# A change to a kernel

A Trainium2 kernel in raw Bass. Each change is traced through the code before it is run; then its result is given, and at the end why.

## The inputs

From the reference program:

~~~python
kernel_name = 'mk_gnn_resnorm_d2_gnn_r64_e0b596'
~~~

The reference program's inputs, by name, type and shape:

~~~text
x: float32 [100000, 32]
src: int32 [25000]
dst: int32 [25000]
edge_attr_16: float32 [25000, 16]
L0_gnn_drone_feat: float32 [64, 16]
L0_gnn_node_W: float32 [64, 32]
L0_gnn_node_b: float32 [64]
L0_gnn_drone_W: float32 [64, 16]
L0_gnn_drone_b: float32 [64]
L0_gnn_convW0: float32 [256, 64]
L0_gnn_att_src0: float32 [4, 64]
L0_gnn_att_dst0: float32 [4, 64]
L0_gnn_convb0: float32 [64]
L0_gnn_ln_g0: float32 [64]
L0_gnn_ln_b0: float32 [64]
L0_gnn_convW1: float32 [256, 64]
L0_gnn_att_src1: float32 [4, 64]
L0_gnn_att_dst1: float32 [4, 64]
L0_gnn_convb1: float32 [64]
L0_gnn_ln_g1: float32 [64]
L0_gnn_ln_b1: float32 [64]
L0_gnn_out_W: float32 [32, 64]
L0_gnn_out_b: float32 [32]
L1_gnn_W_bond: float32 [16, 1024]
L1_gnn_b_bond: float32 [1024]
L1_gnn_W_ih: float32 [96, 32]
L1_gnn_W_hh: float32 [96, 32]
L1_gnn_b_ih: float32 [96]
L1_gnn_b_hh: float32 [96]
~~~

## The kernel

This version passes the check below. Parts that the changes do not touch are left out, as marked.

~~~python
import numpy as np
import concourse.bass as bass
from concourse import mybir
from contextlib import ExitStack
F32 = mybir.dt.float32
I32 = mybir.dt.int32
ALU = mybir.AluOpType
ACT = mybir.ActivationFunctionType
AX = mybir.AxisListType
P = 128
N_NODES, N_EDGES = 100000, 25000
XF, HF, HEADS, BONDF, STEPS = 32, 64, 4, 16, 4
T = -(-N_EDGES // P)
EP = P * T
DB = -(-N_NODES // (16 * P))
NP = DB * 16 * P
NROWS = NP + EP
BT = 28
# ... lines 19 to 29 left out
K_ID, K_C64, K_C32, K_LT = (i * P for i in range(4))
K_J2, K_J4 = 4 * P, 4 * P + 2
# ... lines 32 to 37 left out
W_IH = W_XW[1] + 512
W_HH = W_IH + 3 * P
W_COL = W_HH + 3 * P
(C_NODEB, C_DRONEB, C_OUTB, C_BIHR, C_BIHZ, C_BIHN, C_BHHR, C_BHHZ, C_BHHN) = range(9)
C_CONVB, C_G, C_B = [9, 12], [10, 13], [11, 14]
# ... lines 43 to 55 left out
D_BC = [D_C0 + 1, D_C0 + 2]
D_OBC, D_EPS, D_BR, D_BZ, D_NBZ = D_C0 + 3, D_C0 + 4, D_C0 + 5, D_C0 + 6, D_C0 + 7
D_END = D_C0 + 8
def build(nc, x, src, dst, attr, consts, weights, prep, bondw, sel, out):
    ctx = ExitStack()
    with ctx:
# ... lines 62 to 83 left out
        r2 = sb("r2", T * HF)
        r3 = sb("r3", 2 * QB * 512)
        stage = sb("stage", 2 * BT * HF)
        l12 = sb("l12", 12 * T)
# ... lines 88 to 90 left out
        ps = ctx.enter_context(nc.psum_tensor("ps", [P, 8, 512], F32))
        def k(c, n=P):
            return kc[:, c:c + n]
        ident = k(K_ID)
        def col(c):
            return wt[:, W_COL + c:W_COL + c + 1]
        def dcol(c):
            return dv[:, c:c + 1]
# ... lines 99 to 102 left out
        ns_f, nl_f, pm, sm, last, ns_neg, nl_neg, pm_neg, sm_neg = (carve(T) for _ in range(9))
# ... lines 104 to 113 left out
        def barrier(eng, who, clear=()):
# ... lines 115 to 123 left out
        def phase_sems(phase, names):
            return [nc.alloc_semaphore(name=f"{phase}_{n}") for n in names.split()]
# ... lines 126 to 314 left out
        def lay(region, n):
            off[0] += n
            return region[:, off[0] - n:off[0]]
        xr, xt_b = [lay(r2, 512) for _ in range(2)], [lay(r2, 512) for _ in range(2)]
        hb, h1b, zc, sq, tn = ([lay(r2, 1024) for _ in range(2)] for _ in range(5))
# ... lines 320 to 325 left out
        x1_blk = x1_tab[0:NP, :].rearrange("(b p n) f -> b p (n f)", p=P, n=16)
        out_blk = out[0:NP, :].rearrange("(b p n) f -> b p (n f)", p=P, n=16)
        def blk(ap, b):
            return ap[bass.ds(b, 1)].rearrange("o p f -> (o p) f")
        def pairs(eng, first, n, body):
            if n - first > 1:
                with eng.Fori(first // 2, n // 2) as i:
                    body(2 * i, i, 2)
            if n % 2:
                body(n - 1, n // 2, 1)
# ... lines 336 to 339 left out
        def dense_sp(sp, first, n):
            def load(b, s):
                sp.dma_start(xr[s], blk(x_blk, b)).then_inc(dn[s], 16)
            def store(b, s):
                sp.wait_ge(dn_t1e, b + s + 3)
                sp.dma_start(blk(h1_blk, b + s), h1o[s]).then_inc(dn_st, 16)
                sp.wait_ge(dn_xe, b + s + 3)
                sp.dma_start(blk(x1_blk, b + s), x1o[s]).then_inc(dn_st, 16)
                sp.wait_ge(dn_st, 32 * b + 32 * s + 32)
                sp.sem_inc(dn_free, 1)
# ... lines 350 to 479 left out
        def dense_dve(dve, first, n, between=None):
# ... lines 481 to 564 left out
        def carry_dve(dve, ends, kk, row, op0, op1, first, reverse=False):
# ... lines 566 to 606 left out
        def gat_logits(l):
# ... lines 608 to 612 left out
            def sp_(sp):
                def load(b, slot):
                    if l == 0:
                        sp.dma_start(stg[slot].rearrange("p (d c) -> p d c", d=2),
                                     r1[:].rearrange("p (d c) -> p d c", d=2)[:, :, bass.ds(b * SB, SB)])\
                            .then_inc(s_in[slot], 16)
                    else:
                        sp.dma_start(stg[slot], r2[:, bass.ds(b * (BT * HF), BT * HF)])\
                            .then_inc(s_in[slot], 16)
                        sp.dma_start(ht[slot][:, :, :, 1, :],
                                     blk(h1d_dram, b).rearrange("p (q h c) -> p q h c", q=QB, h=2)
                                     ).then_inc(s_inh[slot], 16)
                def body(b, half, slot, ahead=True):
                    if ahead:
                        sp.wait_ge(s_l12, b + 1)
                        sp.sem_inc(s_off, 1)
                        sp.wait_ge((x_in, h1_in)[l], b + 2)
                        load(b + 1, 1 - slot)
                    sp.wait_ge(s_ht, QB * b + QB + ahead_ht)
                    sp.dma_start(blk(ht_dram[l], b), ht_flat[slot]).then_inc(s_st, 16)
                    if l == 0:
                        sp.dma_start(blk(xt_dram, b), xtb[slot]).then_inc(s_st, 16)
                    sp.wait_ge(s_st, (32 - 16 * l) * b + (32 - 16 * l))
                    sp.sem_inc(s_free, 1)
# ... lines 637 to 701 left out
        def softmax_dve(dve, l):
# ... lines 703 to 714 left out
            e, sf, mf, mr, t0, t1, tot = nar
# ... lines 716 to 743 left out
            dve.sem_inc(sx_act, 1)
# ... lines 745 to 767 left out
        def softmax_act(act, l):
            e, sf, mf, mr, t0, t1, tot = nar
# ... lines 770 to 782 left out
        def gat_values(l):
            sems = phase_sems(f"v{l}", "in0 in1 mm pr fd y")
# ... lines 785 to 788 left out
            def sp_(sp):
                def load(b, slot):
                    sp.dma_start(ht_flat[slot], blk(ht_dram[l], b)).then_inc(s_in[slot], 16)
                def body(b, half, slot):
                    sp.wait_ge(s_y, PB * b + 1)
                    load(b + 1, 1 - slot)
# ... lines 795 to 800 left out
                def body(b, half, slot):
                    pe.wait_ge(s_in[slot], 16 * half + 16)
                    for j in range(PB):
                        pe.wait_ge(s_pr, PB * b + j + 1)
                        for d in range(2):
                            m = mm(ps[:, 2 * (j % 2) + d, :], ht[slot][:, j // 2, j % 2, d, :],
                                   wt[:, W_XW[l]:W_XW[l] + 512], start=True, stop=True)
                        m.then_inc(s_mm, 1)
                loop(pe, EB, body)
            def dve_(dve):
                v = nc.vector
                def finish(b, j):
# ... lines 813 to 816 left out
                    v.tensor_reduce(y64[:, :, bass.ds(b * BT + 2 * j, 2)].rearrange("p f t -> p t f"),
                                    fold[g].rearrange("p (t h f) -> p t f h", t=2, h=HEADS),
                                    AX.X, ALU.add).then_inc(s_y, 1)
# ... lines 820 to 832 left out
                dve.sem_inc(s_pr, 2)
# ... lines 834 to 837 left out
        def tile_flags(dve, flag):
            nc.vector.tensor_copy(steps.rearrange("p (i t) -> p i t", t=T),
                                  flag.unsqueeze(1).broadcast_to([P, 16, T])).then_inc(sc, 1)
# ... lines 841 to 854 left out
        def gat_post(l):
            sems = phase_sems(f"p{l}", "in0 in1 sel tmp row tr st z zc sq v sd rs rt re r tn rl hn to oe free dma")
# ... lines 857 to 867 left out
            def sp_(sp):
                def load(b, slot):
                    if l == 0:
                        sp.dma_start(res[slot].rearrange("p (q h c) -> p q h c", q=QB, h=2),
                                     blk(ht_dram[0], b).rearrange("p (q h d c) -> p q h d c", q=QB, h=2, d=2)
                                     [:, :, :, 1, :]).then_inc(s_in[slot], 16)
                    else:
                        sp.dma_start(res[slot], blk(h1d_dram, b)).then_inc(s_in[slot], 16)
                        sp.dma_start(xin[slot].rearrange("p (q c) -> p q c", q=QB),
                                     blk(xt_dram, b).rearrange("p (q d c) -> p q d c", q=QB, d=2)
                                     [:, :, 1, :]).then_inc(s_in[slot], 16)
                def body(b, half, slot, ahead=True):
                    if ahead:
                        sp.wait_ge(s_oe, NU * b + 2)
                        load(b + 1, 1 - slot)
                    if l == 0:
                        sp.wait_ge(s_hn, NU * b + NU)
                        sp.dma_start(blk(h1d_dram, b), hout[slot]).then_inc(s_dma, 16)
                        sp.wait_ge(s_dma, 16 * b + 16)
                        sp.sem_inc(s_free, 1)
                if l == 0:
                    sp.sem_inc(s_free, 2)
                for part, c in zip(psel, (0, 1024)):
                    sp.dma_start(part, sel[0:8, c:c + part.shape[1]]).then_inc(s_sel, 16)
# ... lines 892 to 896 left out
            def pe_(pe):
                mm, tr = nc.tensor.matmul, nc.tensor.transpose
                def body(b, half, slot):
                    pe.wait_ge(s_row, b + 1)
                    for i, couple in couples:
                        w = NU * b + i
                        def stats(kk):
                            for g, q0, nq in couple:
                                pe.wait_ge(s_sq, per * w + 2 * kk + g + 1)
                                for j in range((2 - kk) * nq):
                                    c = 2 + 2 * kk
                                    m = mm(ps[:, 4 + g, c * j:c * (j + 1)], psq[g][:, j * P:(j + 1) * P],
                                           k((K_J2, K_J4)[kk], c), start=True, stop=True)
                                m.then_inc(s_v, 1)
                            for g, q0, nq in couple:
                                pe.wait_ge(s_rs, per * w + 2 * kk + g + 1)
                                tr(ps[0:4 * nq, 4 + g, P:2 * P], prs[g][:, 0:4 * nq], ident).then_inc(s_rt, 1)
# ... lines 914 to 920 left out
                        for g, q0, nq in couple:
                            pe.wait_ge(s_oe, w + g + 1)
                            for j in range(2 * nq):
                                c = (2 * q0 + j) * P
                                t = tr(ps[:, g, j * P:(j + 1) * P], stg[slot][:, c:c + P], ident)
# ... lines 926 to 931 left out
                        for g, q0, nq in couple:
                            pe.wait_ge(s_hn, w + g + 1)
                            ho = hout[slot][:, q0 * 256:(q0 + nq) * 256]
                            if l == 0:
                                for j in range(2 * nq):
                                    t = tr(ps[:, 6 + g, j * P:(j + 1) * P], ho[:, j * P:(j + 1) * P], ident)
                                t.then_inc(s_to, 1)
                            else:
# ... lines 940 to 942 left out
                                mm(ps[:, 6 + g, 0:m], k(K_C32), xin[slot][:, q0 * P:q0 * P + m],
# ... lines 944 to 948 left out
                        if l == 1:
                            stats(1)
                            for g, q0, nq in couple:
                                pe.wait_ge(s_tn, 2 * w + 2 + g + 1)
                                for j in range(nq):
                                    t = tr(ps[:, g, j * P:(j + 1) * P], ptn[g][:, j * P:(j + 1) * P], ident)
# ... lines 955 to 957 left out
            def act_(act):
                a = nc.scalar.activation
                def body(b, half, slot):
                    for i, couple in couples:
                        w = NU * b + i
                        def stats(kk):
                            for g, q0, nq in couple:
                                act.wait_ge(s_v, per * w + 2 * kk + g + 1)
                                a(prs[g][:, 0:4 * nq], ps[:, 4 + g, 0:4 * nq], ACT.Sqrt,
                                  bias=dcol(D_EPS)).then_inc(s_sd, 1)
                            for g, q0, nq in couple:
                                act.wait_ge(s_rt, per * w + 2 * kk + g + 1)
                                a(prt[g][0:4 * nq, :], ps[0:4 * nq, 4 + g, P:2 * P],
                                  ACT.Identity).then_inc(s_re, 1)
                        for g, q0, nq in couple:
                            act.wait_ge(s_tr, w + g + 1)
                            a(pst[g][:, 0:nq * 256], ps[:, g, 0:nq * 256], ACT.Identity).then_inc(s_st, 1)
                        for g, q0, nq in couple:
                            act.wait_ge(s_z, per * w + g + 1)
                            a(psq[g][:, 0:nq * 256], ps[:, 2 + g, 0:nq * 256], ACT.Square,
                              bias=dcol(D_BC[l])).then_inc(s_sq, 1)
                            a(pzc[g][:, 0:nq * 256], ps[:, 2 + g, 0:nq * 256], ACT.Identity,
                              bias=dcol(D_BC[l])).then_inc(s_zc, 1)
                        stats(0)
                        for g, q0, nq in couple:
                            act.wait_ge(s_tn, per * w + g + 1)
                            a(ptn[g][:, 0:nq * 256], ptn[g][:, 0:nq * 256], ACT.Relu, bias=col(C_B[l]),
                              scale=col(C_G[l])).then_inc(s_rl, 1)
                        if l == 1:
                            for g, q0, nq in couple:
                                m = nq * P
                                act.wait_ge(s_z, 2 * w + 2 + g + 1)
                                a(psq[g][:, 0:m], ps[:, 6 + g, 0:m], ACT.Square,
                                  bias=dcol(D_OBC)).then_inc(s_sq, 1)
                                a(pzc[g][:, 0:m], ps[:, 6 + g, 0:m], ACT.Identity,
                                  bias=dcol(D_OBC)).then_inc(s_zc, 1)
                            stats(1)
                loop(act, EB, body)
            def dve_(dve):
                v = nc.vector
                def sums(b, slot):
                    v.tensor_tensor(ptmp.rearrange("p (t f) -> p t f", f=HF),
                                    pm[:, bass.ds(b * BT, BT)].unsqueeze(2).broadcast_to([P, BT, HF]),
                                    carry[:, 0:HF].unsqueeze(1).broadcast_to([P, BT, HF]),
# ... lines 1002 to 1006 left out
                def body(b, half, slot):
# ... lines 1008 to 1011 left out
                    for i, couple in couples:
                        w = NU * b + i
                        def norm(kk):
                            for g, q0, nq in couple:
                                dve.wait_ge(s_sd, per * w + 2 * kk + g + 1)
                                v.reciprocal(prs[g][:, 0:4 * nq], prs[g][:, 0:4 * nq]).then_inc(s_rs, 1)
                            for g, q0, nq in couple:
                                n = nq * (256, P)[kk]
                                dve.wait_ge(s_r, per * w + 2 * kk + g + 1)
                                dve.wait_ge(s_zc, per * w + 2 * kk + g + 1)
                                v.tensor_tensor(ptn[g][:, 0:n], pzc[g][:, 0:n], ps[:, 4 + g, 0:n],
                                                ALU.mult).then_inc(s_tn, 1)
                        norm(0)
                        for g, q0, nq in couple:
                            dve.wait_ge(s_rl, w + g + 1)
                            v.tensor_tensor(hout[slot][:, q0 * 256:(q0 + nq) * 256],
                                            res[slot][:, q0 * 256:(q0 + nq) * 256],
                                            ptn[g][:, 0:nq * 256], ALU.add).then_inc(s_hn, 1)
                        if l == 1:
                            norm(1)
                        for g, q0, nq in couple:
                            dve.wait_ge(s_to, w + g + 1)
                            if l == 0:
                                v.tensor_copy(r2[:, bass.ds(b * (BT * HF) + q0 * 256, nq * 256)],
                                              ps[:, 6 + g, 0:nq * 256]).then_inc(s_oe, 1)
                            else:
                                v.tensor_copy(r2[:, bass.ds(b * (BT * XF) + q0 * P, nq * P)],
                                              ps[:, g, 0:nq * P]).then_inc(s_oe, 1)
                    dve.wait_ge(s_oe, NU * b + NU + 2)
                    dve.sem_inc(rows_ready, 1)
                dve.sem_inc(s_oe, 2)
# ... lines 1043 to 1198 stand in the diff
        hd = r3[:, 0:T * XF]
        y32 = r1[:, 0:T * XF].rearrange("p (f t) -> p f t", t=T)
        ag = r1[:, T * XF:2 * T * XF]
        uw = l12[:, 0:4 * 512]
        vb = l12[:, 2048:2048 + P]
        mi = [sem(f"mi_in{s}") for s in range(2)]
        mi_tr, mi_cp, ld_bond, ld_uw = sem("mi_tr"), sem("mi_cp"), sem("ld_bond"), sem("ld_uw")
        def init_sp(sp):
            def load(b, slot):
                sp.dma_start(stg[slot].rearrange("p (d c) -> p d c", d=2),
                             r1[:].rearrange("p (d c) -> p d c", d=2)[:, :, bass.ds(b * SB, SB)])\
                    .then_inc(mi[slot], 16)
            sp.dma_start(bondv, sort_s[1:EP + 1, 2:PAY].rearrange("(p t) c -> p t c", t=T)).then_inc(ld_bond, 16)
            sp.dma_start(l12[:, 0:2176], bondw).then_inc(ld_uw, 16)
            sp.wait_ge(got_x1, 2 * ALL)
            load(0, 0)
            with sp.Fori(0, EB // 2) as i:
                for s in range(2):
                    sp.wait_ge(mi_cp, 4 * i + 2 * s + 1)
                    load(2 * i + s + 1, 1 - s)
        def init_pe(pe):
            tr = nc.tensor.transpose
            def body(b, half, slot):
                pe.wait_ge(mi[slot], 16 * half + 16)
                pe.wait_ge(mi_cp, 2 * b + 1)
                for d in range(2):
                    for q in range(QB):
                        t = tr(ps[:, 2 * d + q // 4, (q % 4) * P:(q % 4 + 1) * P],
                               stg[slot][:, d * SB + q * P:d * SB + (q + 1) * P], ident)
                t.then_inc(mi_tr, 1)
            loop(pe, EB, body)
        def init_act(act):
            a = nc.scalar.activation
            def body(b, half, slot):
                act.wait_ge(mi_tr, b + 1)
                for o, d in ((hs, 0), (hd, 1)):
                    for p, (c, n) in enumerate(PARTS):
                        last_ = a(o[:, bass.ds(b * SB + c, n)], ps[:, 2 * d + p, 0:n], ACT.Identity)
                last_.then_inc(mi_cp, 2)
            act.sem_inc(mi_cp, 1)
            loop(act, EB, body)
        mg = [sem(f"mg_in{s}") for s in range(2)]
        mg_mm, mg_v, mg_pr, mg_rd, mg_y = (sem(f"mg_{n}") for n in ("mm", "v", "pr", "rd", "y"))
        hq = [stage[:, s * SB:(s + 1) * SB] for s in range(2)]
# ... lines 1243 to 1246 left out
        def msg_sp(sp):
            def load(b, slot):
                sp.dma_start(hq[slot], hd[:, bass.ds(b * SB, SB)]).then_inc(mg[slot], 16)
            load(0, 0)
            with sp.Fori(0, EB // 2) as i:
                for s in range(2):
                    sp.wait_ge(mg_y, 2 * QB * i + QB * s + 1)
                    load(2 * i + s + 1, 1 - s)
# ... lines 1255 to 1264 left out
        def msg_dve_group(dve, m, b, q):
# ... lines 1266 to 1268 left out
            for r in range(2):
                dve.wait_ge(mg_mm, w + r + 1)
                v.tensor_tensor(
                    mprod[r].rearrange("p (t i k) -> p t i k", t=2, k=BONDF),
                    ps[:, 3 + 2 * r:5 + 2 * r, :].rearrange("p t (i k) -> p t i k", k=BONDF),
                    bondv[:, bass.ds(b * BT + 4 * q + 2 * r, 2), :].unsqueeze(2)
                    .broadcast_to([P, 2, XF, BONDF]), ALU.mult).then_inc(mg_pr, 1)
            for r in range(2):
                dve.wait_ge(mg_pr, w + r + 3)
                v.tensor_reduce(msum[:, r * 64:(r + 1) * 64],
                                mprod[r].rearrange("p (u k) -> p u k", k=BONDF), AX.X, ALU.add).then_inc(mg_rd, 1)
            dve.wait_ge(mg_v, u + 1)
            dve.wait_ge(mg_rd, w + 2)
            v.tensor_tensor(y32[:, :, bass.ds(b * BT + 4 * q, 4)].rearrange("p f t -> p t f"),
                            msum.rearrange("p (t f) -> p t f", f=XF),
                            ps[:, 7, 0:P].rearrange("p (t f) -> p t f", f=XF), ALU.add).then_inc(mg_y, 1)
            dve.wait_ge(mg_y, u + 2)
        def msg_pe(pe):
            def body(b, half, slot):
                pe.wait_ge(mg[slot], 16 * half + 16)
                for q in range(QB):
                    msg_pe_group(pe, 0, b, hq[slot], q)
            loop(pe, EB, body)
        def msg_dve(dve):
            def body(b, half, slot):
                for q in range(QB):
                    msg_dve_group(dve, 0, b, q)
            dve.sem_inc(mg_pr, 2)
            dve.sem_inc(mg_y, 1)
            loop(dve, EB, body)
        ering = [stage[:, s * SB:(s + 1) * SB] for s in range(2)]
        etmp = stage[:, 2 * SB:3 * SB]
# ... lines 1301 to 1303 left out
        r_tmp, r_row, r_st, r_free = (sem(f"r_{n}") for n in ("tmp", "row", "st", "free"))
        def form_rows(dve, b, slot, tmp, row, before):
            v = nc.vector
            v.tensor_tensor(etmp.rearrange("p (t f) -> p t f", f=XF),
                            pm_s[:, bass.ds(b * BT, BT)].unsqueeze(2).broadcast_to([P, BT, XF]),
                            carry[:, 0:XF].unsqueeze(1).broadcast_to([P, BT, XF]), ALU.mult).then_inc(tmp, 1)
            dve.wait_ge(tmp, before + b + 1)
            v.tensor_tensor(ering[slot].rearrange("p (t f) -> p t f", f=XF),
                            y32[:, :, bass.ds(b * BT, BT)].rearrange("p f t -> p t f"),
                            etmp.rearrange("p (t f) -> p t f", f=XF), ALU.add).then_inc(row, 1)
            dve.wait_ge(row, before + b + 1)
        def rows_dve(dve, m):
            def body(b, half, slot):
                dve.wait_ge(r_free, EB * m + b + 1)
                form_rows(dve, b, slot, r_tmp, r_row, EB * m)
            if m == 0:
                dve.sem_inc(r_free, 2)
            loop(dve, EB, body)
            dve.wait_ge(r_free, EB * (m + 1) + 2)
        def rows_sp(sp, m):
            def body(b, half, slot):
                sp.wait_ge(r_row, EB * m + b + 1)
                sp.dma_start(agg_tab[0:EP, :].rearrange("(p t) f -> p (t f)", t=T)
                             [:, bass.ds(b * SB, SB)], ering[slot]).then_inc(r_st, 16)
                sp.wait_ge(r_st, 16 * EB * m + 16 * b + 16)
                sp.sem_inc(r_free, 1)
            loop(sp, EB, body)
            sp.sem_inc(agg_stored, 1)
        es = {n: sem(f"e_{n}") for n in ("tmp", "row", "tr", "at", "mm", "rz", "u", "n", "dc", "h")}
        def srcgru_pe(pe, m):
            s = es
            mm, tr = nc.tensor.matmul, nc.tensor.transpose
            def body(b, half, slot):
# ... lines 1337 to 1344 left out
                for p, (c, n) in enumerate(PARTS):
# ... lines 1346 to 1348 left out
                    for g in range(2):
                        mm(ps[:, 4 * p + g, 0:n], gate(W_IH, g), e_at[p], start=True, stop=False)
                        mm(ps[:, 4 * p + g, 0:n], gate(W_HH, g), h, start=False, stop=True).then_inc(s["mm"], 1)
                    mm(ps[:, 4 * p + 2, 0:n], gate(W_HH, 2), h, start=True, stop=True).then_inc(s["mm"], 1)
# ... lines 1353 to 1355 left out
        def srcgru_act(act, m):
            s = es
            a = nc.scalar.activation
            def body(b, half, slot):
                for p, (c, n) in enumerate(PARTS):
                    w = 2 * EB * m + 2 * b + p
                    act.wait_ge(s["tr"], w + 1)
                    a(e_at[p], ps[:, 4 * p + 3, 0:n], ACT.Identity).then_inc(s["at"], 1)
                for p, (c, n) in enumerate(PARTS):
                    w = 2 * EB * m + 2 * b + p
                    act.wait_ge(s["mm"], 4 * w + 1)
                    a(e_r[p], ps[:, 4 * p, 0:n], ACT.Sigmoid, bias=dcol(D_BR)).then_inc(s["rz"], 1)
                    act.wait_ge(s["mm"], 4 * w + 2)
                    a(e_z[p], ps[:, 4 * p + 1, 0:n], ACT.Sigmoid, bias=dcol(D_BZ)).then_inc(s["rz"], 1)
                for p, (c, n) in enumerate(PARTS):
                    act.wait_ge(s["u"], 2 * EB * m + 2 * b + p + 1)
                    a(e_n[p], e_u[p], ACT.Tanh, bias=col(C_BIHN)).then_inc(s["n"], 1)
            loop(act, EB, body)
        def new_input(dve, s, w, p, hn, inp, dc):
            n = PARTS[p][1]
            dve.wait_ge(s["mm"], 4 * w + 3)
            dve.wait_ge(s["rz"], 2 * w + 1)
            nc.vector.scalar_tensor_tensor(out=e_u[p], in0=ps[:, hn, 0:n], scalar=col(C_BHHN),
                                           in1=e_r[p], op0=ALU.add, op1=ALU.mult).then_inc(s["dc"], 1)
            dve.wait_ge(s["dc"], dc)
            dve.wait_ge(s["mm"], 4 * w + 4)
            nc.vector.tensor_tensor(e_u[p], e_u[p], ps[:, inp, 0:n], ALU.add).then_inc(s["u"], 1)
        def new_state(dve, s, w, p, old, new, dc):
            v = nc.vector
            dve.wait_ge(s["n"], w + 1)
            v.tensor_tensor(e_d[p], old, e_n[p], ALU.subtract).then_inc(s["dc"], 1)
            dve.wait_ge(s["dc"], dc)
            dve.wait_ge(s["rz"], 2 * w + 2)
            v.tensor_tensor(e_d[p], e_d[p], e_z[p], ALU.mult).then_inc(s["dc"], 1)
            dve.wait_ge(s["dc"], dc + 1)
            v.tensor_tensor(new, e_d[p], e_n[p], ALU.add).then_inc(s["h"], 1)
        def srcgru_dve(dve, m):
            def body(b, half, slot):
                form_rows(dve, b, slot, es["tmp"], es["row"], EB * m)
                for p in range(2):
                    new_input(dve, es, 2 * EB * m + 2 * b + p, p, 4 * p + 2, 4 * p + 3,
                              6 * EB * m + 6 * b + p + 1)
                for p, (c, n) in enumerate(PARTS):
                    h = hs[:, bass.ds(b * SB + c, n)]
                    new_state(dve, es, 2 * EB * m + 2 * b + p, p, h, h, 6 * EB * m + 6 * b + 2 * p + 3)
            if m == 0:
                dve.sem_inc(es["h"], 2)
            loop(dve, EB, body)
        ed = {n: sem(f"d_{n}") for n in ("in0", "in1", "tr", "at", "mm", "rz", "u", "n", "dc", "h", "st", "free")}
        fring = [stage[:, (2 + s) * SB:(3 + s) * SB] for s in range(2)]
        def dst_sp(sp, m):
            s = ed
            def load(b, slot):
                sp.wait_ge(agg_in, EB * m + b + 1)
                sp.dma_start(fring[slot], ag[:, bass.ds(b * SB, SB)]).then_inc(s[f"in{slot}"], 16)
            def body(b, slot, ahead=True):
                sp.wait_ge(s["h"], 2 * EB * m + 2 * b + 4)
                sp.dma_start(hd[:, bass.ds(b * SB, SB)], hq[slot]).then_inc(s["st"], 16)
                sp.wait_ge(s["st"], 16 * EB * m + 16 * b + 16)
                sp.sem_inc(s["free"], 1)
                if ahead:
                    load(b + 2, slot)
# ... lines 1418 to 1425 left out
        def dst_msg(eng, gru, msg):
            def body(b, half, slot):
                before = gru(b, half, slot)
                for q in range(QB):
                    if before[q]:
                        before[q]()
                    msg(b - 1, 1 - slot, q)
# ... lines 1433 to 1440 left out
        def dst_pe(pe, m):
            s = ed
            mm, tr = nc.tensor.matmul, nc.tensor.transpose
            def gru(b, half, slot):
                def parts(p):
# ... lines 1446 to 1455 left out
                    def r_z():
                        pe.wait_ge(s["at"], w + 1)
                        for g in range(2):
                            mm(ps[:, g, 0:n], gate(W_IH, g), e_at[p], start=True, stop=False)
                            mm(ps[:, g, 0:n], gate(W_HH, g), h, start=False, stop=True).then_inc(s["mm"], 1)
                    def new():
                        mm(ps[:, 2, 0:n], gate(W_HH, 2), h, start=True, stop=True).then_inc(s["mm"], 1)
                        pe.wait_ge(s["rz"], 2 * w + 1)
                        mm(ps[:, 0, 0:n], gate(W_IH, 2), e_at[p], start=True, stop=True).then_inc(s["mm"], 1)
# ... lines 1465 to 1471 left out
        def dst_act(act, m):
            s = ed
            a = nc.scalar.activation
            def body(b, half, slot):
                for p, (c, n) in enumerate(PARTS):
                    w = 2 * EB * m + 2 * b + p
                    act.wait_ge(s["tr"], w + 1)
                    a(e_at[p], ps[:, 0, 0:n], ACT.Identity).then_inc(s["at"], 1)
                    act.wait_ge(s["mm"], 4 * w + 1)
                    a(e_r[p], ps[:, 0, 0:n], ACT.Sigmoid, bias=dcol(D_BR)).then_inc(s["rz"], 1)
                    act.wait_ge(s["mm"], 4 * w + 2)
                    a(e_z[p], ps[:, 1, 0:n], ACT.Sigmoid, bias=dcol(D_BZ)).then_inc(s["rz"], 1)
                    act.wait_ge(s["u"], w + 2)
                    a(e_n[p], e_u[p], ACT.Tanh, bias=col(C_BIHN)).then_inc(s["n"], 1)
            loop(act, EB, body)
        def dst_dve(dve, m):
            s = ed
            def gru(b, half, slot):
                def parts(p):
                    c, n = PARTS[p]
                    w = 2 * EB * m + 2 * b + p
                    def first():
                        new_input(dve, s, w, p, 2, 0, 3 * w + 1)
                    def second():
                        if p == 0:
                            dve.wait_ge(s["free"], EB * m + b + 1)
# ... lines 1498 to 1500 left out
            if m == 0:
                dve.sem_inc(s["u"], 1)
                dve.sem_inc(s["h"], 2)
                dve.sem_inc(s["free"], 2)
# ... lines 1505 to 1507 left out
        fs = {n: sem(f"f_{n}") for n in ("ld", "y", "c", "zc", "sq", "v", "sd", "rs", "rt", "re", "r", "o", "to",
# ... lines 1509 to 1515 left out
        def final_sp(sp):
            sp.dma_start(fsel, sel[:, 1024:1536]).then_inc(fs["ld"], 16)
            sp.dma_start(x1s, xs_dram).then_inc(fs["ld"], 16)
        def final_pe(pe):
            mm, tr = nc.tensor.matmul, nc.tensor.transpose
            def body(b, half, slot):
                for p, (c, n) in enumerate(PARTS):
                    w = 2 * b + p
                    pe.wait_ge(fs["y"], w + 1)
                    mm(ps[:, 4 * p, 0:n], k(K_C32), e_u[p], start=True, stop=True).then_inc(fs["c"], 1)
                for p, (c, n) in enumerate(PARTS):
                    w = 2 * b + p
                    pe.wait_ge(fs["sq"], w + 1)
# ... lines 1529 to 1532 left out
                for p, (c, n) in enumerate(PARTS):
                    pe.wait_ge(fs["rs"], 2 * b + p + 1)
                    tr(ps[0:n // XF, 4 * p + 1, P:2 * P], f_rs[p], ident).then_inc(fs["rt"], 1)
                for p, (c, n) in enumerate(PARTS):
                    pe.wait_ge(fs["re"], 2 * b + p + 1)
# ... lines 1538 to 1551 left out
            def body(b, half, slot):
                for p, (c, n) in enumerate(PARTS):
                    act.wait_ge(fs["c"], 2 * b + p + 1)
                    a(e_z[p], ps[:, 4 * p, 0:n], ACT.Square).then_inc(fs["sq"], 1)
                    a(e_r[p], ps[:, 4 * p, 0:n], ACT.Identity).then_inc(fs["zc"], 1)
                for p, (c, n) in enumerate(PARTS):
                    act.wait_ge(fs["v"], 2 * b + p + 1)
                    a(f_rs[p], ps[:, 4 * p + 1, 0:n // XF], ACT.Sqrt, bias=dcol(D_EPS)).then_inc(fs["sd"], 1)
                for p, (c, n) in enumerate(PARTS):
                    act.wait_ge(fs["rt"], 2 * b + p + 1)
                    a(f_rt[p], ps[0:n // XF, 4 * p + 1, P:2 * P], ACT.Identity).then_inc(fs["re"], 1)
# ... lines 1563 to 1591 left out
        def _(sp):
# ... lines 1593 to 1596 left out
            barrier(sp, "sp", dense_sems)
# ... lines 1598 to 1605 left out
            barrier(sp, "sp", gru_sems)
# ... lines 1607 to 1621 left out
        def _(pe):
# ... lines 1623 to 1653 left out
        def _(act):
# ... lines 1655 to 1677 left out
        def _(dve):
# ... lines 1679 to 1714 left out
        def _(pool):
# ... lines 1716 to 1795 left out
def kernel(**inputs):
# ... lines 1797 to 1821 left out
        for to, name, at in ((at_s, "src", (0,)), (at_d1, "dst", (4, 8)), (at_d2, "src", (8,))):
# ... lines 1823 to 1848 left out
    sel = np.concatenate([diag(np.ones((1, 64), f4), 16), diag(np.ones((1, 32), f4), 16)], 1)
# ... lines 1850 to 1862 left out
~~~

## The check

Each version is built for the chip and then run in the instruction-level simulator with its race detector on. The run must end, and the outputs must be finite and agree with the reference within bounds. A version can fail by a data race, a semaphore race, a deadlock, NaN or inf, wrong values, a read of memory that it has not written, or a refusal by the build. The simulator fills memory that was never written with NaN and refuses most reads of bytes that still belong to an earlier tile.

## Change 1, to the kernel above

~~~diff
--- before.py
+++ after.py
@@ -1043,156 +1043,247 @@
                 loop(dve, EB, body)
             return sp_, pe_, act_, dve_, sems
         off[0] = 0
-        gxr, gx, gh, g_r, g_z, g_w, g_u, g_n, g_d, go = ([lay(r2, 512) for _ in range(2)] for _ in range(10))
-        gru_sems = phase_sems("q", "in0 in1 sel tr x mm rz u n zh dc h y c zc sq v sd rs rt re r o to oe free st")
-        gi = gru_sems[0:2]
-        (q_sel, q_tr, q_x, q_mm, q_rz, q_u, q_n, q_zh, q_dc, q_h, q_y, q_c, q_zc, q_sq, q_v, q_sd, q_rs, q_rt, q_re,
-         q_r, q_o, q_to, q_oe, q_free, q_st) = gru_sems[2:]
-        qsel = l12[0:16, 0:512]
-        table = stage[:, 0:2]
-        qrs = [g_n[s][:, 0:16] for s in range(2)]
-        qrt = [g_n[s][0:16, P:2 * P] for s in range(2)]
+        gxr, gxa, gxb, gh, g_r, g_z, g_u, g_y = ([lay(r2, 512) for _ in range(3)] for _ in range(8))
+        gx = [gxa, gxb]
+        g_v, g_s = lay(r2, 48), lay(r2, 48)
+        g_o = [stage[:, s * 512:(s + 1) * 512] for s in range(3)]
+        g_q = stage[:, 1536:2048]
+        gru_sems = phase_sems("q", "in0 in1 in2 tr x mr mn mz r z n u zh m h y c e sq v sd rs o st free")
+        gi = gru_sems[0:3]
+        (q_tr, q_x, q_mr, q_mn, q_mz, q_r, q_z, q_n, q_u, q_zh, q_m, q_h, q_y, q_c, q_e, q_sq, q_v, q_sd, q_rs,
+         q_o, q_st, q_free) = gru_sems[3:]
         phase_over(gru_sems)
+        FULL = DB // 3
+        TRIPS = -(-DB // 3)
+        LOOPED = (FULL - 5) // 2
         def gate(w, g):
             return wt[:, w + g * P:w + (g + 1) * P]
+        def slots(t):
+            return 3 if not isinstance(t, int) or t < FULL else DB - 3 * FULL if t < TRIPS else 0
+        def gru_phases(eng, phase):
+            for t in range(3):
+                phase(t, t % 2)
+            with eng.Fori(0, LOOPED) as i:
+                phase(2 * i + 3, 1)
+                phase(2 * i + 4, 0)
+            for t in range(2 * LOOPED + 3, TRIPS + 1):
+                phase(t, t % 2)
+        def spread(t, first):
+            n, gap = slots(t), 2 if slots(t) == 3 else 1
+            return {first + gap * s: s for s in range(3)} if n else {}
         def dgru_sp(sp):
-            def load(b, slot):
-                sp.dma_start(gxr[slot], blk(x1_blk, b)).then_inc(gi[slot], 16)
-            def body(b, i, ns):
-                for s in range(ns):
-                    sp.wait_ge(q_oe, b + s + 2 + 1)
-                    sp.dma_start(blk(out_blk, b + s), go[s]).then_inc(q_st, 16)
-                    sp.wait_ge(q_st, 16 * b + 16 * s + 16)
+            def load(t, s):
+                sp.dma_start(gxr[s], blk(x1_blk, 3 * t + s)).then_inc(gi[s], 16)
+            def store(t, s):
+                sp.wait_ge(q_o, 3 * t + s + 1)
+                sp.dma_start(blk(out_blk, 3 * t + s), g_o[s]).then_inc(q_st, 16)
+            def phase(t, par):
+                after = 3 if not isinstance(t, int) else slots(t + 2)
+                for s in range(after):
+                    sp.wait_ge(q_tr, 3 * t + 3 + s + 1)
+                    load(t + 2, s)
+                if isinstance(t, int) and t == 0:
+                    return
+                before = 3 if not isinstance(t, int) else slots(t - 1)
+                for s in range(before):
+                    store(t - 1, s)
+                for s in range(before):
+                    sp.wait_ge(q_st, 48 * t - 48 + 16 * (s + 1))
                     sp.sem_inc(q_free, 1)
-            sp.dma_start(qsel, sel[:, 1024:1536]).then_inc(q_sel, 16)
             sp.wait_ge(put_x1, ALL)
-            sp.sem_inc(q_free, 2)
-            load(0, 0)
-            load(1, 1)
-            with sp.Fori(0, DB // 2 - 1) as i:
-                sp.wait_ge(q_tr, 2 * i + 2)
-                load(2 * i + 2, 0)
-                load(2 * i + 3, 1)
-                body(2 * i, i, 2)
-            sp.wait_ge(q_tr, DB - 1)
-            load(DB - 1, 0)
-            body(DB - 3, DB // 2 - 1, 2)
-            body(DB - 1, DB // 2, 1)
+            for s in range(3):
+                load(0, s)
+            for s in range(3):
+                sp.wait_ge(q_tr, s + 1)
+                load(1, s)
+            gru_phases(sp, phase)
             sp.sem_inc(out_done, 1)
         def dgru_pe(pe):
             mm, tr = nc.tensor.matmul, nc.tensor.transpose
-            def body(b, i, ns):
-                for s in range(ns):
-                    pe.wait_ge(gi[s], 16 * i + 16)
-                    pe.wait_ge(q_oe, b + s + 1)
-                    for j in range(4):
-                        t = tr(ps[:, 6 + s, j * P:(j + 1) * P], gxr[s][:, j * P:(j + 1) * P], ident)
-                    t.then_inc(q_tr, 1)
-                for st in range(STEPS):
-                    for s in range(ns):
-                        c = 8 * i + ns * st + s
-                        if st == 0:
-                            pe.wait_ge(q_x, b + s + 1)
-                        else:
-                            pe.wait_ge(q_h, c - ns + 1)
-                        for g in (1, 0, 2):
-                            mm(ps[:, 3 * s + g, :], gate(W_HH, g), (gx if st == 0 else gh)[s],
-                               start=True, stop=True).then_inc(q_mm, 1)
-                for s in range(ns):
-                    pe.wait_ge(q_y, b + s + 1)
-                    mm(ps[:, 3 * s, :], k(K_C32), g_u[s], start=True, stop=True).then_inc(q_c, 1)
-                for s in range(ns):
-                    pe.wait_ge(q_sq, b + s + 1)
-                    for j in range(4):
-                        m = mm(ps[:, 3 * s + 1, 4 * j:4 * j + 4], g_z[s][:, j * P:(j + 1) * P], k(K_J4, 4),
-                               start=True, stop=True)
-                    m.then_inc(q_v, 1)
-                for s in range(ns):
-                    pe.wait_ge(q_rs, b + s + 1)
-                    tr(ps[0:16, 3 * s + 1, P:2 * P], qrs[s], ident).then_inc(q_rt, 1)
-                for s in range(ns):
-                    pe.wait_ge(q_re, b + s + 1)
-                    for j in range(4):
-                        m = mm(ps[:, 3 * s + 1, j * P:(j + 1) * P], qsel[:, j * P:(j + 1) * P], qrt[s],
-                               start=True, stop=True)
-                    m.then_inc(q_r, 1)
-                for s in range(ns):
-                    pe.wait_ge(q_o, b + s + 1)
-                    for j in range(4):
-                        t = tr(ps[:, 6 + s, j * P:(j + 1) * P], g_d[s][:, j * P:(j + 1) * P], ident)
-                    t.then_inc(q_to, 1)
-            pe.wait_ge(q_sel, 16)
-            pairs(pe, 0, DB, body)
+            def head(t, s):
+                pe.wait_ge(gi[s], 16 * t + 16)
+                if not isinstance(t, int) or t or s:
+                    pe.wait_ge(q_x, 3 * t + s)
+                for j in range(4):
+                    x_ = tr(ps[:, 6, j * P:(j + 1) * P], gxr[s][:, j * P:(j + 1) * P], ident)
+                x_.then_inc(q_tr, 1)
+            def centre(t, s):
+                pe.wait_ge(q_y, 3 * t + s + 1)
+                if not isinstance(t, int) or t or s:
+                    pe.wait_ge(q_sq, 3 * t + s)
+                for j in range(4):
+                    x_ = mm(ps[:, 7, j * P:(j + 1) * P], g_y[s][:, j * P:(j + 1) * P], k(K_C32),
+                            start=True, stop=True)
+                x_.then_inc(q_c, 1)
+            def phase(t, par):
+                n = slots(t)
+                first = isinstance(t, int) and t == 0
+                heads = {2: 0, 4: 1, 6: 2} if slots(t + 1) == 3 else {2: 0} if slots(t + 1) else {}
+                centres = {} if first else spread(t, 1 if n == 3 else 0)
+                def z(m):
+                    s = m % n
+                    pe.wait_ge(q_r, 12 * t + m + 1)
+                    mm(ps[:, 2 * s, :], gate(W_HH, 1), gx[par][s] if m < n else gh[s], start=True, stop=True)\
+                        .then_inc(q_mz, 1)
+                for m in range(STEPS * n):
+                    s = m % n
+                    if m and n > 1:
+                        z(m - 1)
+                    if m < n:
+                        pe.wait_ge(q_x, 3 * t + s + 1)
+                        if not first:
+                            pe.wait_ge(q_h, 12 * t + m - 2)
+                    else:
+                        pe.wait_ge(q_h, 12 * t + m - n + 1)
+                    h = gx[par][s] if m < n else gh[s]
+                    mm(ps[:, 2 * s, :], gate(W_HH, 0), h, start=True, stop=True).then_inc(q_mr, 1)
+                    mm(ps[:, 2 * s + 1, :], gate(W_HH, 2), h, start=True, stop=True).then_inc(q_mn, 1)
+                    if n == 1:
+                        z(m)
+                    if m in centres:
+                        centre(t - 1, centres[m])
+                    if m in heads:
+                        head(t + 1, heads[m])
+                if n > 1:
+                    z(STEPS * n - 1)
+                if not n:
+                    for s in range(slots(t - 1)):
+                        centre(t - 1, s)
+            for s in range(3):
+                head(0, s)
+            gru_phases(pe, phase)
         def dgru_act(act):
             a = nc.scalar.activation
-            def body(b, i, ns):
-                a(table[:, 0:1], dcol(D_EPS), ACT.Sigmoid)
-                for s in range(ns):
-                    act.wait_ge(q_tr, b + s + 1)
-                    a(gx[s], ps[:, 6 + s, :], ACT.Identity).then_inc(q_x, 1)
-                for st in range(STEPS):
-                    for s in range(ns):
-                        c = 8 * i + ns * st + s
-                        act.wait_ge(q_mm, 3 * c + 1)
-                        a(g_z[s], ps[:, 3 * s + 1, :], ACT.Sigmoid, bias=dcol(D_BZ)).then_inc(q_rz, 1)
-                        a(g_w[s], ps[:, 3 * s + 1, :], ACT.Sigmoid, bias=dcol(D_NBZ), scale=-1.0)\
-                            .then_inc(q_rz, 1)
-                        act.wait_ge(q_mm, 3 * c + 2)
-                        a(g_r[s], ps[:, 3 * s, :], ACT.Sigmoid, bias=dcol(D_BR)).then_inc(q_rz, 1)
-                    for s in range(ns):
-                        c = 8 * i + ns * st + s
-                        act.wait_ge(q_u, c + 1)
-                        a(g_n[s], g_u[s], ACT.Tanh, bias=col(C_BIHN)).then_inc(q_n, 1)
-                a(table[:, 1:2], dcol(D_EPS), ACT.Sqrt)
-                for s in range(ns):
-                    act.wait_ge(q_c, b + s + 1)
-                    a(g_z[s], ps[:, 3 * s, :], ACT.Square).then_inc(q_sq, 1)
-                    a(g_r[s], ps[:, 3 * s, :], ACT.Identity).then_inc(q_zc, 1)
-                for s in range(ns):
-                    act.wait_ge(q_v, b + s + 1)
-                    a(qrs[s], ps[:, 3 * s + 1, 0:16], ACT.Sqrt, bias=dcol(D_EPS)).then_inc(q_sd, 1)
-                for s in range(ns):
-                    act.wait_ge(q_rt, b + s + 1)
-                    a(qrt[s], ps[0:16, 3 * s + 1, P:2 * P], ACT.Identity).then_inc(q_re, 1)
-            pairs(act, 0, DB, body)
+            def head(t, par, s):
+                act.wait_ge(q_tr, 3 * t + s + 1)
+                if not isinstance(t, int) or t > 1:
+                    act.wait_ge(q_y, 3 * t + s - 5)
+                a(gx[par][s], ps[:, 6, :], ACT.Identity).then_inc(q_x, 1)
+            def centre(t, s):
+                act.wait_ge(q_c, 3 * t + s + 1)
+                if not isinstance(t, int) or t:
+                    act.wait_ge(q_free, 3 * t + s - 2)
+                a(g_o[s], ps[:, 7, :], ACT.Identity).then_inc(q_e, 1)
+                if not isinstance(t, int) or t or s:
+                    act.wait_ge(q_v, 3 * t + s)
+                a(g_q, ps[:, 7, :], ACT.Square).then_inc(q_sq, 1)
+            def root(t, n):
+                act.wait_ge(q_v, 3 * t + n)
+                a(g_v[:, 0:16 * n], g_v[:, 0:16 * n], ACT.Sqrt, bias=dcol(D_EPS), scale=1.0 / XF).then_inc(q_sd, 1)
+            def phase(t, par):
+                n = slots(t)
+                first = isinstance(t, int) and t == 0
+                heads = {3: 0, 5: 1, 7: 2} if slots(t + 1) == 3 else {3: 0} if slots(t + 1) else {}
+                centres = {} if first else spread(t, 2 if n == 3 else 0)
+                def z(m):
+                    act.wait_ge(q_mz, 12 * t + m + 1)
+                    a(g_z[m % n], ps[:, 2 * (m % n), :], ACT.Sigmoid, bias=dcol(D_BZ)).then_inc(q_z, 1)
+                for m in range(STEPS * n):
+                    s = m % n
+                    if m == (8 if n == 3 else 3) and not first:
+                        root(t - 1, 3)
+                    if m and n > 1:
+                        z(m - 1)
+                    act.wait_ge(q_mr, 12 * t + m + 1)
+                    a(g_r[s], ps[:, 2 * s, :], ACT.Sigmoid, bias=dcol(D_BR)).then_inc(q_r, 1)
+                    if n == 1:
+                        z(m)
+                    if m in centres:
+                        centre(t - 1, centres[m])
+                    if m in heads:
+                        head(t + 1, 1 - par, heads[m])
+                    act.wait_ge(q_u, 12 * t + m + 1)
+                    a(g_u[s], g_u[s], ACT.Tanh, bias=col(C_BIHN)).then_inc(q_n, 1)
+                if n > 1:
+                    z(STEPS * n - 1)
+                if not n:
+                    for s in range(slots(t - 1)):
+                        centre(t - 1, s)
+                    root(t - 1, slots(t - 1))
+            for s in range(3):
+                head(0, 0, s)
+            gru_phases(act, phase)
         def dgru_dve(dve):
             v = nc.vector
-            def body(b, i, ns):
-                for st in range(STEPS):
-                    for s in range(ns):
-                        c = 8 * i + ns * st + s
-                        h = (gx if st == 0 else gh)[s]
-                        dve.wait_ge(q_rz, 3 * c + 1)
-                        if st:
-                            dve.wait_ge(q_h, c - ns + 1)
-                        v.tensor_tensor(g_z[s], g_z[s], h, ALU.mult).then_inc(q_zh, 1)
-                        dve.wait_ge(q_mm, 3 * c + 3)
-                        dve.wait_ge(q_rz, 3 * c + 3)
-                        v.scalar_tensor_tensor(out=g_u[s], in0=ps[:, 3 * s + 2, :], scalar=col(C_BHHN),
-                                               in1=g_r[s], op0=ALU.add, op1=ALU.mult).then_inc(q_u, 1)
-                    for s in range(ns):
-                        c = 8 * i + ns * st + s
-                        dve.wait_ge(q_n, c + 1)
-                        v.tensor_tensor(g_d[s], g_w[s], g_n[s], ALU.mult).then_inc(q_dc, 1)
-                        dve.wait_ge(q_dc, c + 1)
-                        dve.wait_ge(q_zh, c + 1)
-                        v.tensor_tensor(gh[s], g_d[s], g_z[s], ALU.add).then_inc(q_h, 1)
-                for s in range(ns):
-                    dve.wait_ge(q_h, 8 * i + ns * (STEPS - 1) + s + 1)
-                    v.tensor_tensor(g_u[s], gx[s], gh[s], ALU.add).then_inc(q_y, 1)
-                for s in range(ns):
-                    dve.wait_ge(q_sd, b + s + 1)
-                    v.reciprocal(qrs[s], qrs[s]).then_inc(q_rs, 1)
-                for s in range(ns):
-                    dve.wait_ge(q_r, b + s + 1)
-                    dve.wait_ge(q_zc, b + s + 1)
-                    v.tensor_tensor(g_d[s], g_r[s], ps[:, 3 * s + 1, :], ALU.mult).then_inc(q_o, 1)
-                for s in range(ns):
-                    dve.wait_ge(q_to, b + s + 1)
-                    dve.wait_ge(q_free, b + s + 1)
-                    v.tensor_copy(go[s], ps[:, 6 + s, :]).then_inc(q_oe, 1)
-            dve.sem_inc(q_oe, 2)
-            pairs(dve, 0, DB, body)
+            def spreads(t, s):
+                dve.wait_ge(q_sq, 3 * t + s + 1)
+                v.tensor_reduce(g_v[:, 16 * s:16 * s + 16], g_q.rearrange("p (n f) -> p n f", f=XF),
+                                AX.X, ALU.add).then_inc(q_v, 1)
+            def inverse(t, n):
+                dve.wait_ge(q_sd, t + 1)
+                v.reciprocal(g_s[:, 0:16 * n], g_v[:, 0:16 * n]).then_inc(q_rs, 1)
+            def scaled(t, s):
+                dve.wait_ge(q_rs, t + 1)
+                dve.wait_ge(q_e, 3 * t + s + 1)
+                o = g_o[s].rearrange("p (n f) -> p n f", f=XF)
+                v.tensor_tensor(o, o, g_s[:, 16 * s:16 * s + 16].unsqueeze(2).broadcast_to([P, 16, XF]),
+                                ALU.mult).then_inc(q_o, 1)
+            def phase(t, par):
+                n = slots(t)
+                first = isinstance(t, int) and t == 0
+                vars_ = {} if first else spread(t, 3 if n == 3 else 0)
+                inv = 9 if n == 3 else 3
+                def old(m):
+                    return gx[par][m % n] if m < n else gh[m % n]
+                def kept(m):
+                    dve.wait_ge(q_z, 12 * t + m + 1)
+                    v.tensor_tensor(g_r[m % n], g_z[m % n], old(m), ALU.mult).then_inc(q_zh, 1)
+                def fresh(m):
+                    dve.wait_ge(q_n, 12 * t + m + 1)
+                    v.scalar_tensor_tensor(out=g_u[m % n], in0=g_z[m % n], scalar=1.0, in1=g_u[m % n],
+                                           op0=ALU.subtract, op1=ALU.mult).then_inc(q_m, 1)
+                def state(m):
+                    dve.wait_ge(q_zh, 12 * t + m + 1)
+                    dve.wait_ge(q_m, 12 * t + m + 1)
+                    v.tensor_tensor(gh[m % n], g_r[m % n], g_u[m % n], ALU.subtract).then_inc(q_h, 1)
+                def total(m):
+                    s = m % n
+                    dve.wait_ge(q_h, 12 * t + m + 1)
+                    if not first:
+                        dve.wait_ge(q_c, 3 * t + s - 2)
+                    v.tensor_tensor(g_y[s], gx[par][s], gh[s], ALU.add).then_inc(q_y, 1)
+                last = STEPS * n - 1
+                for m in range(STEPS * n):
+                    s = m % n
+                    if m and n > 1:
+                        kept(m - 1)
+                        fresh(m - 1)
+                    dve.wait_ge(q_mn, 12 * t + m + 1)
+                    dve.wait_ge(q_r, 12 * t + m + 1)
+                    v.scalar_tensor_tensor(out=g_u[s], in0=ps[:, 2 * s + 1, :], scalar=col(C_BHHN), in1=g_r[s],
+                                           op0=ALU.add, op1=ALU.mult).then_inc(q_u, 1)
+                    if n == 1:
+                        kept(m)
+                        fresh(m)
+                        state(m)
+                    elif m:
+                        state(m - 1)
+                    if m == last and n == 3:
+                        total(m - 2)
+                    if m in vars_:
+                        spreads(t - 1, vars_[m])
+                    if m == inv and not first:
+                        inverse(t - 1, 3)
+                    if not first and n == 3 and m >= inv:
+                        scaled(t - 1, m - inv)
+                    elif m == inv and not first:
+                        for s_ in range(3):
+                            scaled(t - 1, s_)
+                if n == 3:
+                    kept(last)
+                    fresh(last)
+                    total(last - 1)
+                    state(last)
+                    total(last)
+                elif n == 1:
+                    total(last)
+                else:
+                    for s in range(slots(t - 1)):
+                        spreads(t - 1, s)
+                    inverse(t - 1, slots(t - 1))
+                    for s in range(slots(t - 1)):
+                        scaled(t - 1, s)
+            gru_phases(dve, phase)
         hs = r2[:, T * XF:2 * T * XF]
         work = r2[:, T * BONDF:T * XF]
         bondv = r2[:, 0:T * BONDF].rearrange("p (t c) -> p t c", c=BONDF)
~~~

### Trace

1. Inventory of the diff.
 - Layout: r2 gets eight triples of 512 columns (gxr, gxa, gxb, gh, g_r, g_z, g_u, g_y) plus g_v and g_s of 48. stage gets g_o[0..2] and g_q. The table, selector and qrs/qrt tiles go away.
 - Semaphores: 25 names replace 27. FULL, TRIPS, LOOPED, slots, gru_phases and spread are new.
 - SP: loads run two turns ahead; three stores go on q_st, then three waits and three q_free increments.
 - PE: banks 2s (r, then z) and 2s+1 (n), bank 6 (heads), bank 7 (centring).
 - ACT: heads, centres, one Sqrt per turn, z, r, tanh.
 - DVE: gate arithmetic, sum of squares, reciprocal, scaling.

2. Sizes. T = 196, so r2 has 196*64 = 12544 columns; the layout takes 24*512 + 96 = 12384. stage has 2*28*64 = 3584 columns; 2048 are used. The name list has 3 input semaphores and 22 others, and the unpacking has 22 names in the same order. Whether another engine touches `stage` meanwhile is in left-out lines.

3. Turns. DB = 49, FULL = 16, TRIPS = 17, LOOPED = 5. Phases 0, 1, 2 are unrolled, 3 to 12 looped, 13 to 17 unrolled. Slots are 3 up to t = 15, 1 at t = 16, 0 at t = 17. Parity is 1 for odd t inside the loop too. All 49 blocks are covered.

4. Gate arithmetic. `kept` gives z*h in g_r, `fresh` gives (z-1)*n in g_u, and `state` gives g_r - g_u = z*h + (1-z)*n. That is the GRU update. Does `kept` overwrite r too early? With n = 3, z(m-1) on ACT follows tanh(m-1), which waited for q_u, so q_z covers the read of r. With n = 1, z(m) precedes tanh, so only the in-order Vector queue separates u's read from `kept`'s write. The Trainium skill ("VectorE: DVE Perf Modes") says the next op does not start until the pipe empties unless it is not held, and warns only of a read after a write. This is a write after a read; it remains a small doubt about the detector.

5. PSUM banks 0 to 5. Bank 2s: z waits `q_r, 12*t+m+1`, after the sigmoid read r. The next r waits q_h of the previous step of the slot, and `state` waited for q_zh, hence q_z. At a turn's start `12 * t + m - 2` is the count after state 12(t-1)+9+m: at t = 1, m = 0 it is 10, slot 0's last step. The n bank is read by u before the same q_h. `gh` is rewritten only after q_zh, which follows q_mz and so PE's reads.

6. Bank 6. PE's head waits `q_x, 3*t+s`, the copy of the previous head. Head(t+1,1) at PE m = 4 needs ACT's copy at m = 3, which needs only r(3) and z(2), both issued by then. ACT's overwrite of gx[1-par] waits `q_y, 3*t+s-5`: for t = 2, s = 0 that is 1, the total of turn 0 slot 0. Input loads have one semaphore per slot, and load(t+2,s) waits for the transpose of turn t+1, so only one load per semaphore is in flight.

7. Bank 7 and deadlock. PE centres at m = 1, 3, 5, ACT at 2, 4, 6, DVE sums at 3, 5, 7. PE's centre 1 at m = 3 needs q_sq of centre 0, from ACT m = 2. ACT centre 1 at m = 4 needs q_v of sum 0, from DVE m = 3, which needs r(3) and tanh(2), both earlier on ACT. Root at ACT m = 8 needs sum 2 at DVE m = 7, whose u(7) needs r(7). Inverse at DVE m = 9 needs that root. `total(m - 2)` at m = 11 reads state 9, finished at m = 10. No cycle.

8. Last turns. At t = 16, n = 1: centres at m = 0, 1, 2, root and inverse at m = 3, with q_v 48 and q_sd 16. At t = 17: centre(16,0) waits q_free 46, root waits q_v 49, inverse waits q_sd 17, and the store waits q_o 49. SP's last q_st wait is 48*17 - 48 + 16 = 784 = 49*16. All totals agree.

9. Output arithmetic. The matmul with g_y as stationary and K_C32 as moving operand gives node-major centred values, the layout out_blk wants. ACT takes Sqrt of the sum times 1/32 plus epsilon; DVE inverts and scales. g_o is written by ACT (q_e) before `scaled` touches it.

10. Stores. Phase t of SP runs
 `for s in range(before): store(t - 1, s)`
 and only afterwards
 `sp.wait_ge(q_st, 48 * t - 48 + 16 * (s + 1))`, `sp.sem_inc(q_free, 1)`.
 At t = 1 three DMAs are issued, from g_o[0], g_o[1] and g_o[2], each with `.then_inc(q_st, 16)`. The waits are then 16, 32, 48. May the wait for 16 be met by something other than the first store? `store` waits only for q_o before each issue, never for the preceding store's completion. So all three can be in flight when the wait for 16 is reached.

11. The Trainium skill ("DMA: Bandwidth & Descriptors") says that a DMA's 16 comes from engines that finish independently, that completion is not FIFO per issuing engine, and that two DMAs in flight on one semaphore can satisfy a wait meant for the first. So 16 can be reached by the second store, or by parts of several. Only 48 is unambiguous. The replaced code waited `16 * b + 16 * s + 16` right after each single store, before issuing another.

12. Does a later wait protect g_o[0]? ACT's centre(1,0) waits `q_free, 3*1+0-2` = 1, which the first increment meets, right after q_st 16. It then writes g_o[0]. SP's q_st 48 wait orders nothing for that increment. The first store may thus still be reading g_o[0]: a data race follows from the ambiguous wait. In the looped phases it is the same with bases 96, 144 and so on.

13. Weighing. Counts, banks, sizes and the arithmetic close. The fault is q_st's partial waits, first met in phase 1, whenever three stores are outstanding. The ambiguous wait comes before the overwrite of g_o, so the forecast is a semaphore race first, with the data race on g_o[0] as its consequence. The doubt in step 4 ranks below, since it arises only at t = 16.

Verdict before the run: it fails with a semaphore race (chance of passing: 10 in 100).

### Result

The version failed with a semaphore race.

~~~text
SemaphoreRace: SP (I-672) waits for semaphore $192 q_st >= 16, which can be met by SP (I-666) (incremented it to 16) and also by SP (I-670) (incremented it to 48): on hardware the wait may pass after either.
~~~

## Trying a fix

Steps 10 and 11 found this fault. The message's wait, `q_st >= 16` at I-672, is the one for s = 0 at t = 1; I-666 is likely the store of g_o[0], whose increment makes 16, and I-670 that of g_o[2], making 48.

~~~diff
--- before.py
+++ after.py
@@ -1088,7 +1088,6 @@
                 for s in range(before):
                     store(t - 1, s)
-                for s in range(before):
-                    sp.wait_ge(q_st, 48 * t - 48 + 16 * (s + 1))
-                    sp.sem_inc(q_free, 1)
+                sp.wait_ge(q_st, 48 * t - 48 + 16 * before)
+                sp.sem_inc(q_free, before)
             sp.wait_ge(put_x1, ALL)
             for s in range(3):
~~~

The wait now counts every store issued: 48 at t = 1, 768 at t = 16, 784 at t = 17. No later store is issued before it passes. q_free still reaches 3 per full turn, so ACT's thresholds hold. Slots are released together, but none of the three stores depends on a centre that waits for their release, so no cycle appears. The remaining risk is a fault that the first one hid, such as step 4's write after a read at t = 16. Chance of passing: 84 in 100.

The patched version failed with a data race.

~~~text
RaceCondition: Single-core race (core 0)
WRITE(r2) without proper synchronization with prior op READ(r2) which is DVE instruction #6042, but this WRITE is only synchronized with DVE instructions through #6040.
Prior Instruction I-36305 : DVE TensorScalarPtr wait:S[q_r]>=193 out=[dt.float32@r2_set+9216:[[12544, 128], [1, 512]]] in=[dt.float32@ps_set+512:[[4096, 128], [1, 512]], dt.float32@wt_set+2056:[[2063, 128], [1, 1]], dt.float32@r2_set+6144:[[12544, 128], [1, 512]]] op0=AluOpType.add reverse0=False op1=AluOpType.mult reverse1=False apply_transpose=False is_tensor_scalar_addr=False is_scalar_tensor_tensor=True is_tensor_tensor_scan=False negate_second_output=False  update:S[q_u]++1
[cut]
~~~

### A second try, on top of the first

The first fault is gone; the run now reaches another that it hid, the doubt of step 4. The prior instruction, I-36305, waits for `q_r` 193 = 12*16 + 0 + 1: it is u at t = 16, m = 0. It reads r2 at column 6144 = 12*512, g_r[0]. The racing write is cut off in the message; it is likely `kept(0)`, which writes g_r[0] next. With n = 1, ACT issues z(m) before tanh(m), so `kept` reaches its write through q_z alone, and nothing there waited for u. DVE's queue order does not count as completion. With n = 3, z follows the tanh that waited for q_u. The change's order for n = 1 set it off. `kept` needs u's own count, 12*t + m + 1 on q_u, at all four steps; waiting in the n = 1 branch leaves ACT's order alone.

~~~diff
--- before.py
+++ after.py
@@ -1253,4 +1253,5 @@
                                            op0=ALU.add, op1=ALU.mult).then_inc(q_u, 1)
                     if n == 1:
+                        dve.wait_ge(q_u, 12 * t + m + 1)
                         kept(m)
                         fresh(m)
~~~

The waits are for 193 to 196, and each u has been issued on DVE just before, so none can block. Other rewrites by DVE are covered: u's of g_u by q_h through PE, `state`'s of gh by q_zh and q_m, `inverse`'s of g_s by later waits. Of the changed code, only the last turns and the barrier after them remain unproven by a run, with wrong values as the other risk. Chance of passing: 86 in 100.

The patched version passed the check.

The last run confirms both repairs together on the checker; the patched version was not run on a chip. The `q_u` wait gives the order that the second message missed and changes only the one-slot turn. The runs do not show whether a chip would fail by that write after a read. The first patch gives up the release of each `g_o` slot after its own store; all slots of a turn are now released together. That the cut-off write was `kept(0)` was read from printed lines, and the pass agrees with it.

## Why change 1 failed

The rule of the first fault is in the Trainium skill ("DMA: Bandwidth & Descriptors"): DMAs in flight on one semaphore can fill each other's partial counts, and only the full total proves that all the data has landed. The replaced code waited `16 * b + 16 * s + 16` after each single store.

The second run gives the rule of the second fault: the checker does not take issue order on DVE as proof that an earlier read there has finished, even for a later write on DVE. The writer needs to be ordered after the reader's completion, for example by a wait on its increment or by a chain of waits through other engines, as it is with n = 3. The replaced code put its product into `g_z`, not into the `g_r` that u reads.

A chip would be exposed to the first fault too. The early `q_free` lets ACT's `centre(1, 0)`, which waits for 1, overwrite `g_o[0]` while its store may still be reading. That corruption is not run.

The trace in hindsight. The forecast was right about the first failure, and steps 10 to 12 decided it. It was not the only fault, however.

Step 4 found the second one, `kept` overwriting `g_r` after u read it when n = 1, but left it as "a small doubt about the detector". The run after the first repair stopped on it with a data race, so step 13's ranking held only for which fault shows first.

Step 6 is false where it says ACT's copy at m = 3 "needs only r(3) and z(2)". ACT's queue also holds tanh(2), which waits for `q_u`, and outside the first turn `centre(t - 1, 0)` at m = 2, ahead of it. These close without a cycle, so the conclusion stands.

Step 2 left the other users of `stage` to left-out lines; the pass settles that for the checker only.

To carry over. When a change issues several DMAs on one semaphore before waiting, check that each wait asks for the total of all increments issued so far, unless those it does not count are ordered after the ones it counts. Without such an order a smaller count names no particular DMA and must not release its buffer. When a change reuses a tile as scratch, check also that its new writer is ordered after the last reader, by a wait, a chain of waits or an explicit drain, even on the same engine and even in the one short turn where the order differs.
